# A change to a kernel

A Trainium2 kernel in raw Bass. Each change is traced through the code before it is run; then its result is given, and at the end why.

## The inputs

The reference program's inputs, by name, type and shape:

~~~text
x: float32 [8, 256, 128]
ctx_1024: float32 [8, 256, 128]
mask_BxS2_ik0: int32 [8, 256]
mask_BxSxS2_fk1: float32 [8, 256, 256]
L0_attn_Wq: float32 [128, 128]
L0_attn_Wk: float32 [128, 128]
L0_attn_Wv: float32 [128, 128]
L0_attn_Wo: float32 [128, 128]
L0_xattn_Wq: float32 [128, 128]
L0_xattn_bq: float32 [128]
L0_xattn_Wk: float32 [128, 128]
L0_xattn_bk: float32 [128]
L0_xattn_Wv: float32 [128, 128]
L0_xattn_bv: float32 [128]
L0_xattn_Wo: float32 [128, 128]
L0_xattn_bo: float32 [128]
L0_ffn_w_gate: float32 [512, 128]
L0_ffn_w_up: float32 [512, 128]
L0_ffn_w_down: float32 [128, 512]
L1_attn_norm_w: float32 [4, 128]
L1_attn_norm_b: float32 [4, 128]
L1_attn_in_proj_w: float32 [4, 128, 512]
L1_attn_conv_w: float32 [4, 256, 4]
L1_attn_conv_b: float32 [4, 256]
L1_attn_xproj_w: float32 [4, 256, 96]
L1_attn_dtproj_w: float32 [4, 64, 256]
L1_attn_dtproj_b: float32 [4, 256]
L1_attn_A_log: float32 [4, 256, 16]
L1_attn_skip_D: float32 [4, 256]
L1_attn_out_proj_w: float32 [4, 256, 128]
L1_attn_fn_w: float32 [128]
L1_attn_fn_b: float32 [128]
L1_xattn_w_q: float32 [16, 128, 64]
L1_xattn_w_k: float32 [16, 128, 64]
L1_xattn_w_v: float32 [16, 128, 64]
L1_xattn_w_o: float32 [16, 64, 128]
L1_ffn_router_w: float32 [8, 128]
L1_ffn_router_b: float32 [8]
L1_ffn_expert_w: float32 [8, 128, 128]
L1_ffn_expert_b: float32 [8, 128]
~~~

## The kernel

This version passes the check below. Parts that the changes do not touch are left out, as marked.

~~~python
from contextlib import ExitStack
import concourse.bass as bass
from concourse import mybir
ALU = mybir.AluOpType
ACT = mybir.ActivationFunctionType
AX = mybir.AxisListType
F32 = mybir.dt.float32
BF16 = mybir.dt.bfloat16
I32 = mybir.dt.int32
ds = bass.ds
P = 128
B = 8
L = 256
T = B * L
NT = T // P
CH = 512
HALF = 1024
NH = 16
ROUND = 12582912.0
MASKED = -1.0e30
F = 512
# ... lines 22 to 27 left out
class Chip:
# ... lines 29 to 33 left out
    def sb(self, name, shape, dt=F32):
        return self.ctx.enter_context(self.nc.sbuf_tensor(name, shape, dt))
    def psb(self, bank):
        return self.ps[:, bank, :].bitcast(BF16)
class Stage:
# ... lines 39 to 46 left out
    def sb(self, name, shape, dt=F32):
        return self.ctx.enter_context(self.nc.sbuf_tensor(f"{self.name}_{name}", shape, dt))
    def sem(self, name):
        made = self.whole.enter_context(self.nc.semaphore(f"{self.name}_{name}"))
        self.made.append(made)
        return made
def constants(c):
    nc = c.nc
    c.ident = c.sb("ident", [P, P])
    c.identb = c.sb("identb", [P, P], BF16)
# ... lines 57 to 81 left out
class Norm:
# ... lines 83 to 96 left out
    def on_scalar(self, act):
# ... lines 98 to 103 left out
        for h in range(4):
# ... lines 105 to 107 left out
            act.activation(self.rstd[:, h * CH:(h + 1) * CH], self.lnv[:, h * CH:(h + 1) * CH], ACT.Exp,
                           scale=-0.5).then_inc(rstd_done, 1)
# ... lines 110 to 117 left out
def norm_stage(c, name, src, dst, gain=None, bias=None, add_to=None, prefetch=None, cleared=()):
    nc = c.nc
    with Stage(c, name) as s:
# ... lines 121 to 126 left out
        with nc.Block() as block:
# ... lines 128 to 145 left out
            def _(act):
# ... lines 147 to 150 left out
                for h in range(4):
                    act.wait_ge(var_done, base + h + 1)
                    act.activation(lnv[:, h * CH:(h + 1) * CH], c.ps[:, 4 + h, :], ACT.Ln,
                                   bias=c.eps[:, 0:1]).then_inc(lnv_done, 1)
                    act.wait_ge(lnv_done, base + h + 1)
                    act.activation(rstd[:, h * CH:(h + 1) * CH], lnv[:, h * CH:(h + 1) * CH], ACT.Exp,
                                   scale=-0.5).then_inc(rstd_done, 1)
            @block.vector
            def _(dve):
                for h in range(4):
                    cols = slice(h * CH, (h + 1) * CH)
# ... lines 162 to 170 left out
def opening_stage(c, g):
# ... lines 172 to 176 left out
    NPAIR = NH // 2
    with Stage(c, "la") as s:
# ... lines 179 to 220 left out
        def tokens(b):
            return slice(b * L, (b + 1) * L)
# ... lines 223 to 228 left out
        with nc.Block() as block:
# ... lines 230 to 479 left out
            def _(dve):
# ... lines 481 to 503 left out
                def for_later(b, m):
# ... lines 505 to 516 left out
                    if (b, m) == (2, 3):
                        dve.wait_ge(mask_done, 4)
                        dve.tensor_tensor(c.present[:, :], c.present[:, :], absent[:, :], ALU.mult).then_inc(mask_done, 1)
                    if (b, m) in ((2, 4), (2, 6), (3, 0)):
                        k = ((2, 4), (2, 6), (3, 0)).index((b, m))
                        dve.wait_ge(ffn_in, 48)
                        dve.tensor_reduce(part[:, k:k + 1], ternary_of[k][0], AX.XY if k < 2 else AX.X, ALU.add,
                                          apply_absolute_value=True).then_inc(sums, 1)
                    if (b, m) == (4, 0):
                        dve.wait_ge(mean_done, 1)
                        dve.tensor_scalar(c.wmean[:, :], c.ps[:, W, 0:3], 1.0 / (F * P), 1e-5, ALU.mult, ALU.max).then_inc(step, 1)
                    if (b, m) == (4, 3):
                        dve.wait_ge(step, 1)
                        dve.reciprocal(wscale[:, :], c.wmean[:, :]).then_inc(step, 1)
                    if (b, m) in ((4, 4), (4, 6), (5, 0)):
                        k = ((4, 4), (4, 6), (5, 0)).index((b, m))
                        dve.wait_ge(step, 2)
                        dve.tensor_scalar(row(k, 0), ternary_of[k][0], wscale[:, k:k + 1], ROUND, ALU.mult, ALU.add).then_inc(step, 1)
                    if (b, m) == (5, 6):
                        dve.wait_ge(step, 5)
                        dve.tensor_scalar(wq[:, :, F:2 * F], wq[:, :, 0:F], ROUND, 1.0, ALU.subtract, ALU.min).then_inc(step, 1)
# ... lines 538 to 541 left out
                    if (b, m) == (7, 0):
                        dve.wait_ge(small_in, 16 * 8)
                        dve.tensor_scalar(c.bqk[:, 0:1], c.bqk[:, 0:1], 8.0 ** -0.5, None, ALU.mult).then_inc(qcopied, 1)
                def features(b):
                    p = b % 2
                    dve.wait_ge(exp_done, b + 1)
                    if b >= 2:
                        dve.wait_ge(scores, (b - 1) * NPAIR)
                        dve.wait_ge(qc_done, b - 1)
                        dve.wait_ge(qm_done, NPAIR * (b - 1))
                    dve.scalar_tensor_tensor(out=qk[:, p, :, :].rearrange("p a l -> p (a l)"), in0=c.ps[:, W, :],
                                             scalar=0.0, in1=low[:, :], op0=ALU.max, op1=ALU.add).then_inc(feat, 1)
# ... lines 554 to 556 left out
                    dve.tensor_tensor_scan(cum[:, :], ones[:, :], qk[:, p, 1, :], 0.0, ALU.mult, ALU.add).then_inc(cum_done, 1)
                def invert(b):
                    dve.wait_ge(den_done, b + 1)
                    dve.reciprocal(rec[:, b % 2, :], c.ps[:, W, L:2 * L]).then_inc(rec_done, 1)
                def keep_causal(b, m):
                    j = b * NPAIR + m
                    dve.wait_ge(scores, j + 1)
                    if j >= NPAIR:
                        dve.wait_ge(pv, (j - NPAIR) // 2 + 1)
                    dve.tensor_tensor(sc[:, slots(j), 0:3:2, :],
                                      c.ps[:, banks(j), 0:3 * P].rearrange("p r (a q) -> p r a q", a=3)[:, :, 0:3:2, :],
                                      tri[:, :].unsqueeze(1).unsqueeze(1).broadcast_to([P, 2, 2, P]), ALU.mult).then_inc(sc_dve, 1)
                def divide(b):
# ... lines 570 to 574 left out
                    dve.tensor_tensor(on[:, :], c.ps[:, PV, 0:L], rec[:, p, :], ALU.mult).then_inc(scaled, 1)
                def finish(b):
                    dve.wait_ge(out_done, b + 1)
                    dve.tensor_tensor(c.xT[:, tokens(b)], c.xT[:, tokens(b)], c.ps[:, W, 0:L], ALU.add).then_inc(x_done, 1)
# ... lines 579 to 583 left out
                for b in range(B):
                    for m in range(NPAIR):
# ... lines 586 to 597 left out
                dve.tensor_copy(c.wguT[:, :], c.psb(2)[:, 0:8 * P]).then_inc(qcopied, 1)
                dve.tensor_copy(c.wdT[:, :, :], c.psb(4)[:, 0:4 * P].rearrange("p (t d) -> p t d", t=4)).then_inc(qcopied, 1)
                finish(B - 1)
def cross_attention_stage(c, name, D, masked_rows, weights):
# ... lines 602 to 605 left out
    QB = max(1, OG // 2)
# ... lines 607 to 615 left out
    SCALE = float(D) ** -0.5
# ... lines 617 to 627 left out
    with Stage(c, name) as s:
# ... lines 629 to 647 left out
        (consts, ctx_in, proj, evac, neg_done, km_done, scores, s_free, shifted, max_done,
         exp_done, rec_done, pr_done, turned, pT_done, pv, oT_done, out_done, x_done, member_done) = (s.sem(n) for n in (
            "consts ctx_in proj evac neg_done km_done scores s_free shifted max_done exp_done "
            "rec_done pr_done turned pT_done pv oT_done out_done x_done member_done").split())
        flat = pr[:, :, :, :].rearrange("p a t k -> p (a t k)")
        norm = Norm(c, flat[:, 0:T], flat[:, T:2 * T], pT[:, 0:RT // 2, :, :].rearrange("p a t q -> p (a t q)"))
        def looped(eng, body):
            body(0, 0, True, True, False)
            body(1, 1, True, False, False)
            with eng.Fori(1, B // 2 - 1) as i:
                body(i * 2, 0, False, False, False)
                body(i * 2 + 1, 1, False, False, False)
            body(B - 2, 0, False, False, False)
            body(B - 1, 1, False, False, True)
# ... lines 662 to 666 left out
        def late(n, lag, b, p, first):
            if n >= lag:
                return [(n - lag, b, p, first)] if n - lag < NH else []
            return [] if first else [(n - lag + NH, b - 1, 1 - p, False)]
# ... lines 671 to 681 left out
        with nc.Block() as block:
# ... lines 683 to 691 left out
            def _(pool):
# ... lines 693 to 701 left out
                def body(b, p, fresh, first, last):
                    for n in range(NH):
                        pool.wait_ge(rec_done, b * NH + n + 1)
                        r = n % RP
                        pool.tensor_tensor(pr[:, r, :, :], pr[:, r, :, :],
                                           rec[:, r, :].unsqueeze(2).broadcast_to([P, 2, L]), ALU.mult).then_inc(pr_done, 1)
                looped(pool, body)
            @block.tensor
            def _(pe):
# ... lines 711 to 713 left out
                def project(b, n, first, second):
# ... lines 715 to 721 left out
                    if 6 + n == WO and not first and not second:
                        pe.wait_ge(x_done, b - 1)
                    if n < NQK:
                        w, src = (wq, c.xn) if n < QB else (wk, c.cT)
                        for j in range(min(2, OG)):
                            gr = 2 * (n % QB) + j
                            mm = pe.matmul(bank[:, j * L:(j + 1) * L], w[:, gr * P:(gr + 1) * P],
                                           src[:, ds(b * L, L)], start=True, stop=True)
# ... lines 730 to 736 left out
                def score_pair(b, p, n, first):
# ... lines 738 to 747 left out
                    for t in range(2):
                        for r in range(2):
                            row = slice(64 * r, 64 * r + 64)
# ... lines 751 to 755 left out
                def turn(b, n, first):
# ... lines 757 to 759 left out
                    for kt in range(2):
                        for t in range(2):
                            mm = pe.transpose(c.ps[:, 2 + n % 2, kt * L + t * P:kt * L + (t + 1) * P],
                                              pr[:, n % RP, t, kt * P:(kt + 1) * P], c.ident[:, :])
                    mm.then_inc(turned, 1)
# ... lines 765 to 790 left out
                def out_projection(b, fresh, last):
# ... lines 792 to 794 left out
                    if not fresh:
                        pe.wait_ge(x_done, b - 1)
# ... lines 797 to 804 left out
                def step(b, p, n, first):
                    for a, b_, p_, f in late(n, LAG, b, p, first):
                        turn(b_, a, f)
                    for g, b_, p_, f in groups(n, b, p, first):
                        weigh(b_, p_, g, f)
# ... lines 810 to 819 left out
                looped(pe, body)
# ... lines 821 to 823 left out
            def evacuate_turned(eng, b, n, first):
                eng.wait_ge(turned, b * NH + n + 1)
                if n >= RT or not first:
                    eng.wait_ge(pv, b * NG + (n - RT) // GRP + 1)
                src = c.ps[:, 2 + n % 2, :]
                dst = pT[:, n % RT, :, :].rearrange("p t q -> p (t q)")
                if small:
                    eng.tensor_copy(dst, src).then_inc(pT_done, 1)
                else:
                    eng.activation(dst, src, ACT.Copy).then_inc(pT_done, 1)
            @block.scalar
            def _(act):
                norm.on_scalar(act)
                def evacuate(b, p, n, first, second):
                    act.wait_ge(proj, b * NP + n + 1)
                    bank = c.ps[:, projection_bank(n), :]
                    if n < NQK:
                        scale = SCALE if n < QB else 1.0
                        if n == 0 and not first and not second:
                            act.wait_ge(pv, b * NG - NG)
                        if small:
                            if n == 1:
                                act.activation(mr[:, p, :], c.maskrow[:, ds(b, 1), :].rearrange("p a k -> p (a k)"), ACT.Copy)
                            act.activation(q[:, p, 0, :] if n < QB else k[:, p, :], bank[:, 0:L], ACT.Identity, scale=scale,
                                           bias=c.bqk[:, n:n + 1]).then_inc(evac, 1)
                        else:
                            gr = 2 * (n % QB)
                            act.activation((q if n < QB else k)[:, p, gr:gr + 2, :].rearrange("p j l -> p (j l)"), bank,
                                           ACT.Copy, scale=scale).then_inc(evac, 1)
                        return
                    act.activation(v[:, p, :, :, :].rearrange("p t i (a c) -> p (t i) a c", c=40)[:, :, :, 0:D],
                                   bank[:, 0:L].rearrange("p (i a d) -> p i a d", a=4, d=D),
                                   ACT.Copy).then_inc(evac, 1)
                if small:
                    act.activation(cb[:, :], c.cT[:, 0:L], ACT.Copy).then_inc(ctx_in, 1)
                    act.wait_ge(consts, 4)
                def keys_of_pair(b, p, n):
                    a = head(n)
                    act.activation(km[:, p, n // 2, :], k[:, p, :], ACT.Copy, scale=member[:, a:a + 1]).then_inc(km_done, 1)
# ... lines 863 to 869 left out
                def step(b, p, n, first):
                    if masked_rows:
                        for a, b_, p_, f in late(n, LAG, b, p, first):
                            evacuate_turned(act, b_, a, f)
                def body(b, p, fresh, first, last):
                    for n in range(NH):
# ... lines 876 to 885 left out
                        if n >= RP or not first:
                            act.wait_ge(turned, b * NH + n - RP + 1)
                        act.wait_ge(max_done, b * NH + n + 1)
                        for t in range(2):
                            a = act.activation(pr[:, n % RP, t, :], sm[:, n % 2, t, :], ACT.Exp,
                                               bias=mx[:, n % 2, t:t + 1], scale=-1.0,
                                               accum_out=den[:, n % RP, t:t + 1])
                        a.then_inc(exp_done, 1)
                        if small and n == 4 and not last:
                            act.wait_ge(proj, b * NP + NP)
                            act.activation(cb[:, :], c.cT[:, ds(b * L + L, L)], ACT.Copy).then_inc(ctx_in, 1)
                looped(act, body)
# ... lines 898 to 900 left out
            def _(dve):
                norm.on_vector(dve)
                def maximum(b, p, n, first):
# ... lines 904 to 907 left out
                    if not small:
                        dve.tensor_tensor(sm[:, n % 2, :, :], bank, m[:, ds(b * 2, 2), :], ALU.mult).then_inc(s_free, 1)
                        dve.wait_ge(s_free, b * NH + n + 1)
                    dve.sem_inc(shifted, 1)
                    for t in range(2):
                        a = dve.tensor_tensor_reduce(sm[:, n % 2, t, :], bank[:, t, :] if small else sm[:, n % 2, t, :],
                                                     mr[:, p, :] if small else neg[:, t, :], -1.0, 3.0e38,
                                                     ALU.add, ALU.min, accum_out=mx[:, n % 2, t:t + 1])
                    a.then_inc(max_done, 1)
                def invert(b, n, first):
# ... lines 918 to 920 left out
                    dve.reciprocal(rec[:, n % RP, :], den[:, n % RP, :]).then_inc(rec_done, 1)
                def output_bank(b, u, first):
                    dve.wait_ge(pv, b * NG + (u + 1) * NG // NO)
                    if small:
                        dve.tensor_scalar(oT[:, 0, :], c.ps[:, O0, 0:L], c.bv[:, 0:1], c.present[:, ds(b, 1)],
                                          ALU.add, ALU.mult).then_inc(oT_done, 1)
# ... lines 927 to 929 left out
                def finish(b):
                    dve.wait_ge(out_done, b)
                    cols = c.xT[:, ds(b * L - L, L)]
                    if small:
                        dve.scalar_tensor_tensor(out=cols, in0=c.ps[:, WO, 0:L], scalar=c.bo[:, 0:1], in1=cols,
                                                 op0=ALU.add, op1=ALU.add).then_inc(x_done, 1)
                    else:
                        dve.tensor_tensor(cols, cols, c.ps[:, WO, 0:L], ALU.add).then_inc(x_done, 1)
                if small:
                    dve.wait_ge(consts, 4)
                    dve.tensor_reduce(member[:, :], mine[:, :, :], AX.X, ALU.add).then_inc(member_done, 1)
                else:
                    dve.wait_ge(c.mask1_in, 16)
                def step(b, p, n, first):
                    for a, b_, p_, f in late(n, 1, b, p, first):
                        invert(b_, a, f)
                    if small:
                        for a, b_, p_, f in late(n, LAG, b, p, first):
                            evacuate_turned(dve, b_, a, f)
                    for g, b_, p_, f in groups(n - 1, b, p, first):
                        if (g + 1) % (NG // NO) == 0:
                            output_bank(b_, (g + 1) // (NG // NO) - 1, f)
                def body(b, p, fresh, first, last):
                    if masked_rows:
                        if not first:
                            dve.wait_ge(max_done, b * NH)
                        if fresh and not first:
                            dve.wait_ge(c.masks_in, 16)
                        dve.tensor_scalar(neg[:, :, :], m[:, ds(b * 2, 2), :], 1.0, 1.0e8,
                                          ALU.subtract, ALU.mult).then_inc(neg_done, 1)
                        dve.wait_ge(neg_done, b + 1)
                    for n in range(NH):
                        maximum(b, p, n, first)
                        step(b, p, n, first)
                        if n == LAG + 4 and not first:
                            finish(b)
                looped(dve, body)
                for n in range(NH, NH + LAG + 2):
                    step(B - 1, 1, n, False)
                finish(B)
def ffn_stage(c, g):
# ... lines 971 to 976 stand in the diff
        inv = s.sb("inv", [P, NT])
        s_gate = s.sb("s_gate", [P, NT])
        s_up = s.sb("s_up", [P, NT])
        xr = s.sb("xr", [P, NT, P])
        xq = s.sb("xq", [P, NT, P], BF16)
# ... lines 982 to 1009 stand in the diff
                c.weights.load(sp, g, 0)
            @block.gpsimd
            def _(pool):
                c.weights.prepare(pool, c, 0)
            @block.tensor
            def _(pe):
                norm.on_tensor(pe)
                for a in range(NB):
                    for k in range(TB):
# ... lines 1019 to 1136 stand in the diff
        xb, gq = RANK + 2 * NS, 4
        self.w_in = c.sb("ma_w_in", [P, 2 * DI])
        self.w_gate = c.sb("ma_w_gate", [P, 2, 2, P])
        self.w_tap = c.sb("ma_w_tap", [P, 2, TAPS, DI])
        self.cwb = c.sb("ma_cwb", [P, DI, TAPS])
        self.w_x = c.sb("ma_w_x", [P, 2, 2, xb])
        self.w_dt = c.sb("ma_w_dt", [xb + 1, 2, DI])
        self.w_out = c.sb("ma_w_out", [P, 2, 2, P])
        self.dD = c.sb("ma_dD", [P, 2, 2, P])
        self.A = c.sb("ma_A", [P, 2, 2, gq, 4])
        self.vec = c.sb("ma_vec", [P, 2, 6])
        self.weights_in, self.tap_w, self.dd_done = (
            c.whole.enter_context(c.nc.semaphore(f"ma_{n}")) for n in ("weights_in", "tap_w", "dd_done"))
    def load(self, sp, g, i):
        b, xb, gq, e32 = i % 2, RANK + 2 * NS, 4, 32
        done = self.weights_in
        if i >= 1:
            sp.wait_ge(self.tap_w, 3 * i)
            sp.wait_ge(done, self.LOADS * i)
        sp.dma_start(self.w_in[:, :], g["m_in"][i]).then_inc(done, 16)
        sp.dma_start(self.cwb[:, :, :], g["m_cw"][i].rearrange("(a c) t -> a c t", a=1).broadcast_to([P, DI, TAPS])).then_inc(done, 16)
        sp.dma_start(self.vec[:, b, 2:3], g["m_nw"][i].rearrange("(p a) -> p a", a=1)).then_inc(done, 16)
        sp.dma_start(self.vec[:, b, 3:4], g["m_nb"][i].rearrange("(p a) -> p a", a=1)).then_inc(done, 16)
        sp.dma_start(self.vec[:, b, 0:2], g["m_cb"][i].rearrange("(h p) -> p h", p=P),
# ... lines 1161 to 1173 left out
    def prepare(self, pool, c, i):
# ... lines 1175 to 1179 left out
        pool.tensor_tensor(self.w_tap[:, b, :, :], self.w_in[:, 0:DI].unsqueeze(1).broadcast_to([P, TAPS, DI]),
                           self.cwb[:, :, :].rearrange("p c t -> p t c"), ALU.mult).then_inc(self.tap_w, 1)
        for h in range(2):
            pool.tensor_scalar(self.dD[:, b, h, :].rearrange("p (q e) -> p q e", q=gq),
                               c.ident[:, :].rearrange("p (e q) -> p q e", q=gq),
                               self.vec[:, b, 4 + h:5 + h], None, ALU.mult).then_inc(self.dd_done, 1)
def mamba_stage(c, g):
    nc = c.nc
    XB = RANK + 2 * NS
    QUARTERS = 4
# ... lines 1190 to 1206 left out
    with Stage(c, "ma") as s:
# ... lines 1208 to 1229 left out
        names = ("consts a_exp a_done centred squared var_done lnv_done rstd_done scaled "
                 "hn_done u_ps u_done z_ps z_done x_ps xp_done dt_ps abs_done exp_done ln_done dt_done dtu_done first_set "
                 "bc_out bt_in ct_in dt_out0 dt_out1 dt_in0 dt_in1 dtu_in0 dtu_in1 da_done dbu_done scan_done "
                 "c_vector c_pool y_done gated out_ps resid kv_w_in kv_ps kv_done kv_out0 kv_out1").split()
        (consts, a_exp, a_done, centred, squared, var_done, lnv_done, rstd_done, scaled,
         hn_done, u_ps, u_done, z_ps, z_done, x_ps, xp_done, dt_ps, abs_done, exp_done, ln_done, dt_done, dtu_done, first_set,
         bc_out, bt_in, ct_in, dt_out0, dt_out1, dt_in0, dt_in1, dtu_in0, dtu_in1, da_done, dbu_done, scan_done,
         c_vector, c_pool, y_done, gated, out_ps, resid, kv_w_in, kv_ps, kv_done, kv_out0, kv_out1) = (s.sem(n) for n in names)
# ... lines 1238 to 1241 left out
        KV_K = 32
# ... lines 1243 to 1246 left out
        def kv_store(sp, j):
# ... lines 1248 to 1253 left out
            else:
                half, t = divmod(j - KV_K, 16)
                dst = c.values_d[t, :, half * CH:(half + 1) * CH]
            sp.dma_start(dst, src).then_inc(kv_out[j % 2], 16)
        def unit(f, h):
            return (2 * f + h) % 3
        def cols(f):
            q = f % QUARTERS
            return slice(q * CH, (q + 1) * CH)
# ... lines 1263 to 1272 left out
        def wait_item(eng, k):
            if on_vector(k):
                eng.wait_ge(c_vector, n_vector(k) + 1)
            else:
                eng.wait_ge(c_pool, n_pool(k) + 1)
        def wait_batch(eng, k0):
            eng.wait_ge(c_vector, n_vector(k0 + 4))
            eng.wait_ge(c_pool, n_pool(k0 + 4))
        with nc.Block() as block:
            @block.sync
            def _(sp):
                kv_weight(sp, 0)
                for f in range(-1, NF):
# ... lines 1286 to 1303 left out
                    for k, (dst, done) in enumerate(((Bt, bt_in), (Ct, ct_in))):
                        sp.dma_start(dst[:, d, :, :].rearrange("p o t -> p (o t)"),
                                     bc_d[d, k * NS:(k + 1) * NS, :].rearrange("(a n o) t -> a n (o t)", a=1, o=NO)
                                     .broadcast_to([E32, NI, NO * CH])).then_inc(done, 16)
# ... lines 1308 to 1314 left out
                    for h in range(2):
# ... lines 1316 to 1319 left out
                        for dst, src, done in ((dtuR, dtu_d, dtu_in[h]), (dtR, dt_d, dt_in[h])):
                            sp.dma_start(dst[:, unit(F, h), :, :].rearrange("p q t -> p (q t)"),
                                         src[d, h].rearrange("(e a q) t -> e a (q t)", a=1, q=GQ)
                                         .broadcast_to([E32, NI, GQ * CH])).then_inc(done, 16)
# ... lines 1324 to 1329 left out
            def _(pool):
# ... lines 1331 to 1341 left out
                def rates(i):
                    pool.wait_ge(a_exp, i + 1)
                    pool.tensor_scalar(A[:, i % 2, :, :, :], A[:, i % 2, :, :, :], -1.0, -1.0e-20, ALU.mult, ALU.min).then_inc(a_done, 1)
                def times_b(k):
# ... lines 1346 to 1350 left out
                    if k >= SLOTS and k % 4 == 0:
                        pool.wait_ge(y_done, (k - SLOTS) // 4 + 1)
                    pool.tensor_tensor(hs[:, k % SLOTS, :, :],
                                       dtuR[:, unit(f, h), q, :].unsqueeze(1).broadcast_to([P, 2, CH]),
                                       rows(Bt, k), ALU.mult).then_inc(dbu_done, 1)
                def times_c(k):
# ... lines 1357 to 1359 left out
                    pool.tensor_tensor(hs[:, k % SLOTS, :, :], hs[:, k % SLOTS, :, :], rows(Ct, k), ALU.mult).then_inc(c_pool, 1)
                def dt_times_u(F):
                    for h in range(2):
                        pool.wait_ge(dt_done, 2 * F + h + 1)
                        pool.tensor_tensor(dtu[:, h, :], dt[:, h, :], u[:, F % 2, h, :], ALU.mult).then_inc(first_set, 1)
# ... lines 1365 to 1383 left out
            def _(pe):
# ... lines 1385 to 1414 left out
                def sum_y(f, j):
# ... lines 1416 to 1422 left out
                    mm.then_inc(y_done, 1)
# ... lines 1424 to 1441 left out
                def centre(G):
                    if G >= QUARTERS:
                        pe.wait_ge(resid, G - QUARTERS + 1)
                    pe.matmul(c.ps[:, PB, :], c.centre[:, :], xm[:, cols(G)], start=True, stop=True).then_inc(centred, 1)
# ... lines 1446 to 1506 left out
            def _(act):
                def decay(k):
# ... lines 1509 to 1518 left out
                    for a in range(2):
                        no = 2 * np_ + a
                        e = act.activation(c.ps[:, 2 * (k % 2) + a, :], dtR[:, unit(f, h), q, :], ACT.Exp,
                                           scale=A[:, (f // QUARTERS) % 2, h, q, no:no + 1])
                    e.then_inc(da_done, 1)
                def kv_copy(j, bank):
# ... lines 1525 to 1527 left out
                    act.activation(kv[:, j % 2, :], c.ps[:, bank, :], ACT.Copy).then_inc(kv_done, 1)
# ... lines 1529 to 1531 left out
                def inv_std(G):
                    act.wait_ge(var_done, G + 1)
                    act.activation(rstd[:, :], c.ps[:, PA, :], ACT.Ln, bias=c.eps[:, 0:1]).then_inc(lnv_done, 1)
                    act.wait_ge(lnv_done, G + 1)
                    act.activation(rstd[:, :], rstd[:, :], ACT.Exp, scale=-0.5).then_inc(rstd_done, 1)
                def affine(G):
# ... lines 1538 to 1540 left out
                    act.activation(hn[:, :], sq[:, :], ACT.Identity, scale=vec[:, b, 2:3], bias=vec[:, b, 3:4]).then_inc(hn_done, 1)
                def silus(F):
                    b = (F // QUARTERS) % 2
                    act.preload_act_table_set("silu_and_others")
                    for h, bank in ((0, PA), (1, PB)):
                        act.wait_ge(u_ps, 2 * F + h + 1)
                        act.activation(u[:, F % 2, h, :], c.ps[:, bank, :], ACT.Silu, bias=vec[:, b, h:h + 1]).then_inc(u_done, 1)
                    for h, bank in ((0, Y[1]), (1, PA)):
                        act.wait_ge(z_ps, 2 * F + h + 1)
                        act.activation(z[:, F % 3, h, :], c.ps[:, bank, :], ACT.Silu).then_inc(z_done, 1)
                    act.preload_act_table_set("natural_log_exp_and_others")
                def x_rows(F):
# ... lines 1553 to 1555 left out
                    act.activation(xp[0:XB, :], c.ps[0:XB, PB, :], ACT.Copy).then_inc(xp_done, 1)
# ... lines 1557 to 1564 left out
                def exponential(F):
                    act.wait_ge(abs_done, F + 1)
                    act.activation(dtu[:, :, :], dtu[:, :, :], ACT.Exp, scale=-1.0).then_inc(exp_done, 1)
                def logarithm(F):
                    act.wait_ge(exp_done, F + 1)
                    act.activation(dtu[:, :, :], dtu[:, :, :], ACT.Ln, bias=c.one[:, 0:1]).then_inc(ln_done, 1)
# ... lines 1571 to 1573 left out
                act.preload_act_table_set("natural_log_exp_and_others")
# ... lines 1575 to 1616 left out
            def _(dve):
# ... lines 1618 to 1628 left out
                def gate(f, h):
# ... lines 1630 to 1671 left out
def expert_stage(c):
    nc = c.nc
    xn = c.xn
    with Stage(c, "moe") as s:
# ... lines 1676 to 1679 left out
        before = s.sb("before", [P, NE, NE])
# ... lines 1681 to 1688 left out
        consts, logits, step, exp_done, picked, turned, pT_done, spread, masked, used, acc = (s.sem(x) for x in (
# ... lines 1690 to 1698 left out
        with nc.Block() as block:
# ... lines 1700 to 1758 left out
            def _(act):
                norm.on_scalar(act)
                for a in range(4):
                    act.wait_ge(routed, a + 1)
                    act.activation(pT[:, a * CH:(a + 1) * CH], c.ps[0:NE, 4 + a, :], ACT.Identity,
                                   bias=c.rb[:, 0:1]).then_inc(biased, 1)
# ... lines 1765 to 1776 left out
            def _(dve):
# ... lines 1778 to 1817 left out
                for gt in range(2):
                    cols = slice(gt * HALF, (gt + 1) * HALF)
                    dve.tensor_tensor(c.xT[:, cols], c.xT[:, cols], pair(2 + gt), ALU.add).then_inc(out_done, 1)
def store_stage(c, g):
    nc = c.nc
    with Stage(c, "store") as s:
        o = s.sb("o", [P, NT, P])
        turned, copied, stored = s.sem("turned"), s.sem("copied"), s.sem("stored")
# ... lines 1826 to 1848 left out
        c.ps = ctx.enter_context(nc.psum_tensor("ps", [P, 8, CH], F32))
        c.xT = c.sb("xT", [P, T])
# ... lines 1851 to 1861 left out
            c.wmean = c.sb("wmean", [P, 3])
# ... lines 1863 to 1873 left out
            c.wguT = c.sb("wguT", [P, 2 * F], BF16)
            c.wdT = c.sb("wdT", [P, 4, P], BF16)
# ... lines 1876 to 1941 left out
~~~

## The check

Each version is built for the chip and then run in the instruction-level simulator with its race detector on. The run must end, and the outputs must be finite and agree with the reference within bounds. A version can fail by a data race, a semaphore race, a deadlock, NaN or inf, wrong values, a read of memory that it has not written, or a refusal by the build. The simulator fills memory that was never written with NaN and refuses most reads of bytes that still belong to an earlier tile.

## Change 1, to the kernel above

~~~diff
--- before.py
+++ after.py
@@ -971,6 +971,7 @@
     nc = c.nc
     TB = CH // P
     NB = NT // TB
+    NPAIR = NT // 2
     with Stage(c, "ffn") as s:
         top = s.sb("top", [P, NT])
         unit = s.sb("unit", [P, NT])
@@ -982,28 +983,19 @@
         xqT = s.sb("xqT", [P, T], BF16)
         gate = s.sb("gate", [P, 2, F])
         hid = s.sb("hid", [P, 2, F])
-        ht = s.sb("ht", [P, 2, 4])
+        ht = s.sb("ht", [P, 2, 4, 2])
         hr = s.sb("hr", [P, 2, F])
-        hq = s.sb("hq", [P, 2, F], BF16)
         hqT = s.sb("hqT", [P, 2, 4, P], BF16)
         y = s.sb("y", [P, 2, P])
         less = s.sb("less", [P, 1])
         (turned, top_done, unit_done, xr_done, xq_done, xq_turned, xqT_done, gu, gate_done, hid_done, ht_top, ht_unit,
-         ht_inv, hr_done, hq_done, hq_turned, hqT_done, down, y_done, y_turned, x_done, less_set) = (s.sem(n) for n in (
+         ht_inv, ht_out, hr_done, hr_turned, hqT_done, down, y_done, y_turned, x_done, less_set) = (s.sem(n) for n in (
             "turned top_done unit_done xr_done xq_done xq_turned xqT_done gu gate_done hid_done ht_top ht_unit "
-            "ht_inv hr_done hq_done hq_turned hqT_done down y_done y_turned x_done less_set").split())
+            "ht_inv ht_out hr_done hr_turned hqT_done down y_done y_turned x_done less_set").split())
         norm = Norm(c, *(s.sb(n, [P, T]) for n in ("sq", "lnv", "rstd")))
-        FIRST, LAST = 4, NT
-        def looped(eng, step):
-            for t in range(FIRST):
-                step(t, t % 2, t)
-            with eng.Fori(FIRST // 2, LAST // 2) as i:
-                for p in range(2):
-                    step(i * 2 + p, p, FIRST)
-            for t in range(LAST, LAST + 3):
-                step(t, t % 2, t)
-        def has(n, lag):
-            return n >= lag and n - lag < NT
+        DOWN, OUT = 5, 6
+        def turn_bank(t):
+            return 4 + 3 * (t % 2)
         with nc.Block() as block:
             @block.sync
             def _(sp):
@@ -1019,118 +1011,168 @@
                         t = a * TB + k
                         mm = pe.transpose(c.ps[:, a, k * P:(k + 1) * P], c.xn[:, t * P:(t + 1) * P], c.ident[:, :])
                     mm.then_inc(turned, 1)
-                for a in range(NB):
+                def turn_tokens(a):
                     pe.wait_ge(xq_done, a + 1)
                     for k in range(TB):
                         t = a * TB + k
                         mm = pe.transpose(c.psb(4 + a)[:, k * P:(k + 1) * P], xq[:, t, :], c.identb[:, :])
                     mm.then_inc(xq_turned, 1)
-                pe.wait_ge(xqT_done, NB)
-                def step(t, p, n):
-                    if has(n, 0):
-                        if n >= 2:
-                            pe.wait_ge(hid_done, t - 1)
-                        pe.matmul(c.ps[:, p, :], xqT[:, ds(t * P, P)], c.wguT[:, 0:F], start=True, stop=True).then_inc(gu, 1)
-                        pe.matmul(c.ps[:, 2 + p, :], xqT[:, ds(t * P, P)], c.wguT[:, F:2 * F],
+                def gate_up(t):
+                    pe.wait_ge(xqT_done, t // TB + 1)
+                    if t < 2:
+                        pe.wait_ge(xr_done, 2 * t + 2)
+                    else:
+                        pe.wait_ge(hid_done, t - 1)
+                    for i in range(2):
+                        pe.matmul(c.ps[:, 2 * (t % 2) + i, :], xqT[:, t * P:(t + 1) * P], c.wguT[:, i * F:(i + 1) * F],
                                   start=True, stop=True).then_inc(gu, 1)
-                    if has(n, 2):
+                def turn_hidden(t):
+                    pe.wait_ge(hr_done, t + 1)
+                    pe.wait_ge(xqT_done, NB)
+                    if t >= 2:
                         pe.wait_ge(hqT_done, t - 1)
-                        if n >= 3:
-                            pe.wait_ge(y_done, t - 2)
+                    for k in range(4):
+                        mm = pe.transpose(c.ps[:, turn_bank(t), k * P:(k + 1) * P], hr[:, t % 2, k * P:(k + 1) * P], c.ident[:, :])
+                    mm.then_inc(hr_turned, 1)
+                def down_projection(j):
+                    if j >= 1:
+                        pe.wait_ge(y_done, 2 * j)
+                    for t in (2 * j, 2 * j + 1):
+                        pe.wait_ge(hqT_done, t + 1)
                         for k in range(4):
-                            mm = pe.matmul(c.ps[:, 5, 0:P], hqT[:, p, k, :], c.wdT[:, k, :], start=(k == 0), stop=(k == 3))
-                        mm.then_inc(down, 1)
-                    if has(n, 3):
-                        pe.wait_ge(y_done, t - 2)
-                        if n >= 4:
-                            pe.wait_ge(x_done, t - 3)
-                        pe.transpose(c.ps[:, 6, 0:P], y[:, 1 - p, :], c.ident[:, :]).then_inc(y_turned, 1)
-                    if has(n, 1):
-                        pe.wait_ge(hq_done, t)
-                        if n >= 2:
-                            pe.wait_ge(hqT_done, t - 1)
-                        for k in range(4):
-                            mm = pe.transpose(c.psb(4)[:, k * P:(k + 1) * P], hq[:, 1 - p, k * P:(k + 1) * P], c.identb[:, :])
-                        mm.then_inc(hq_turned, 1)
-                looped(pe, step)
+                            mm = pe.matmul(c.ps[:, DOWN, (t % 2) * P:(t % 2 + 1) * P], hqT[:, t % 2, k, :], c.wdT[:, k, :],
+                                           start=(k == 0), stop=(k == 3))
+                    mm.then_inc(down, 1)
+                def turn_output(j):
+                    if j >= 1:
+                        pe.wait_ge(x_done, j)
+                    for t in (2 * j, 2 * j + 1):
+                        pe.wait_ge(y_done, t + 1)
+                        mm = pe.transpose(c.ps[:, OUT, (t % 2) * P:(t % 2 + 1) * P], y[:, t % 2, :], c.ident[:, :])
+                    mm.then_inc(y_turned, 1)
+                turn_tokens(0)
+                turn_tokens(1)
+                gate_up(0)
+                turn_tokens(2)
+                turn_tokens(3)
+                gate_up(1)
+                for j in range(NPAIR + 1):
+                    if j + 1 < NPAIR:
+                        gate_up(2 * j + 2)
+                        gate_up(2 * j + 3)
+                    if j >= 1:
+                        down_projection(j - 1)
+                    if j < NPAIR:
+                        turn_hidden(2 * j)
+                        turn_hidden(2 * j + 1)
+                    if j >= 1:
+                        turn_output(j - 1)
             @block.scalar
             def _(act):
                 norm.on_scalar(act)
-                for a in range(NB):
+                def tokens(a):
                     act.wait_ge(xq_turned, a + 1)
                     act.activation(xqT[:, a * CH:(a + 1) * CH], c.psb(4 + a)[:, 0:CH], ACT.Copy).then_inc(xqT_done, 1)
+                def gates(t):
+                    act.wait_ge(gu, t * 2 + 1)
+                    if t >= 2:
+                        act.wait_ge(hid_done, t - 1)
+                    act.activation(gate[:, t % 2, :], c.ps[:, 2 * (t % 2), :], ACT.Silu, scale=s_gate[:, t:t + 1]).then_inc(gate_done, 1)
+                def hidden(t):
+                    act.wait_ge(hr_turned, t + 1)
+                    if t >= 2:
+                        act.wait_ge(down, t // 2)
+                    act.activation(hqT[:, t % 2, :, :].rearrange("p k q -> p (k q)"), c.ps[:, turn_bank(t), :],
+                                   ACT.Identity, bias=less[:, 0:1]).then_inc(hqT_done, 1)
+                def outputs(j):
+                    act.wait_ge(down, j + 1)
+                    act.wait_ge(ht_out, j + 1)
+                    if j >= 1:
+                        act.wait_ge(y_turned, j)
+                    for t in range(2):
+                        act.activation(y[:, t, :], c.ps[:, DOWN, t * P:(t + 1) * P], ACT.Copy,
+                                       scale=ht[:, j % 2, 3, t:t + 1]).then_inc(y_done, 1)
+                act.preload_act_table_set("silu_and_others")
+                tokens(0)
+                tokens(1)
+                act.wait_ge(unit_done, 4)
+                gates(0)
+                tokens(2)
+                tokens(3)
+                gates(1)
                 act.wait_ge(less_set, 1)
-                def step(t, p, n):
-                    if has(n, 0):
-                        act.wait_ge(gu, t * 2 + 1)
-                        if n >= 2:
-                            act.wait_ge(hid_done, t - 1)
-                        act.activation(gate[:, p, :], c.ps[:, p, :], ACT.Silu, scale=s_gate[:, ds(t, 1)]).then_inc(gate_done, 1)
-                    if has(n, 1):
-                        act.wait_ge(hr_done, t)
-                        if n >= 3:
-                            act.wait_ge(hq_turned, t - 2)
-                        act.activation(hq[:, 1 - p, :], hr[:, 1 - p, :], ACT.Identity, bias=less[:, 0:1]).then_inc(hq_done, 1)
-                    if has(n, 1):
-                        act.wait_ge(hq_turned, t)
-                        if n >= 3:
-                            act.wait_ge(down, t - 2)
-                        act.activation(hqT[:, 1 - p, :, :].rearrange("p k q -> p (k q)"), c.psb(4)[:, 0:F],
-                                       ACT.Copy).then_inc(hqT_done, 1)
-                    if has(n, 2):
-                        act.wait_ge(down, t - 1)
-                        if n >= 4:
-                            act.wait_ge(y_turned, t - 3)
-                        act.activation(y[:, p, :], c.ps[:, 5, 0:P], ACT.Copy, scale=ht[:, p, 3:4]).then_inc(y_done, 1)
-                looped(act, step)
+                act.wait_ge(unit_done, 8)
+                for j in range(NPAIR + 1):
+                    if j + 1 < NPAIR:
+                        gates(2 * j + 2)
+                        gates(2 * j + 3)
+                    if j >= 1:
+                        outputs(j - 1)
+                    if j < NPAIR:
+                        hidden(2 * j)
+                        hidden(2 * j + 1)
             @block.vector
             def _(dve):
                 norm.on_vector(dve)
                 dve.memset(less[:, :], -ROUND).then_inc(less_set, 1)
-                for a in range(NB):
-                    dve.wait_ge(turned, a + 1)
-                    dve.tensor_reduce(top[:, a * TB:(a + 1) * TB], c.ps[:, a, :].rearrange("p (t d) -> p t d", t=TB),
-                                      AX.X, ALU.max, apply_absolute_value=True).then_inc(top_done, 1)
-                dve.wait_ge(top_done, NB)
-                dve.tensor_scalar(unit[:, :], top[:, :], 1e-5, 1.0 / 127.0, ALU.max, ALU.mult).then_inc(unit_done, 1)
-                dve.wait_ge(unit_done, 1)
-                dve.reciprocal(inv[:, :], unit[:, :]).then_inc(unit_done, 1)
-                dve.tensor_scalar(s_gate[:, :], unit[:, :], c.wmean[:, 0:1], None, ALU.mult).then_inc(unit_done, 1)
-                dve.tensor_scalar(s_up[:, :], unit[:, :], c.wmean[:, 1:2], None, ALU.mult).then_inc(unit_done, 1)
-                dve.wait_ge(unit_done, 4)
-                for a in range(NB):
-                    tiles = slice(a * TB, (a + 1) * TB)
-                    dve.tensor_tensor(xr[:, tiles, :], c.ps[:, a, :].rearrange("p (t d) -> p t d", t=TB),
-                                      inv[:, tiles].unsqueeze(2).broadcast_to([P, TB, P]), ALU.mult).then_inc(xr_done, 1)
-                for a in range(NB):
-                    tiles = slice(a * TB, (a + 1) * TB)
-                    dve.wait_ge(xr_done, a + 1)
-                    dve.tensor_scalar(xq[:, tiles, :], xr[:, tiles, :], ROUND, ROUND, ALU.add, ALU.subtract).then_inc(xq_done, 1)
-                def step(t, p, n):
-                    if has(n, 0):
+                def quantise(half):
+                    chunks = range(2 * half, 2 * half + 2)
+                    for a in chunks:
+                        dve.wait_ge(turned, a + 1)
+                        dve.tensor_reduce(top[:, a * TB:(a + 1) * TB], c.ps[:, a, :].rearrange("p (t d) -> p t d", t=TB),
+                                          AX.X, ALU.max, apply_absolute_value=True).then_inc(top_done, 1)
+                    tt = slice(half * NT // 2, (half + 1) * NT // 2)
+                    dve.wait_ge(top_done, 2 * half + 2)
+                    dve.tensor_scalar(unit[:, tt], top[:, tt], 1e-5, 1.0 / 127.0, ALU.max, ALU.mult).then_inc(unit_done, 1)
+                    dve.wait_ge(unit_done, 4 * half + 1)
+                    dve.reciprocal(inv[:, tt], unit[:, tt]).then_inc(unit_done, 1)
+                    dve.tensor_scalar(s_gate[:, tt], unit[:, tt], c.wmean[:, 0:1], None, ALU.mult).then_inc(unit_done, 1)
+                    dve.tensor_scalar(s_up[:, tt], unit[:, tt], c.wmean[:, 1:2], None, ALU.mult).then_inc(unit_done, 1)
+                    dve.wait_ge(unit_done, 4 * half + 4)
+                    for a in chunks:
+                        tiles = slice(a * TB, (a + 1) * TB)
+                        dve.tensor_tensor(xr[:, tiles, :], c.ps[:, a, :].rearrange("p (t d) -> p t d", t=TB),
+                                          inv[:, tiles].unsqueeze(2).broadcast_to([P, TB, P]), ALU.mult).then_inc(xr_done, 1)
+                    for a in chunks:
+                        tiles = slice(a * TB, (a + 1) * TB)
+                        dve.wait_ge(xr_done, a + 1)
+                        dve.tensor_scalar(xq[:, tiles, :], xr[:, tiles, :], ROUND, ROUND, ALU.add, ALU.subtract).then_inc(xq_done, 1)
+                def add_output(j):
+                    dve.wait_ge(y_turned, j + 1)
+                    cols = c.xT[:, 2 * j * P:2 * (j + 1) * P]
+                    dve.tensor_tensor(cols, cols, c.ps[:, OUT, 0:2 * P], ALU.add).then_inc(x_done, 1)
+                quantise(0)
+                quantise(1)
+                for j in range(NPAIR):
+                    b = j % 2
+                    for t in (2 * j, 2 * j + 1):
                         dve.wait_ge(gate_done, t + 1)
                         dve.wait_ge(gu, t * 2 + 2)
-                        dve.scalar_tensor_tensor(out=hid[:, p, :], in0=c.ps[:, 2 + p, :], scalar=s_up[:, ds(t, 1)],
-                                                 in1=gate[:, p, :], op0=ALU.mult, op1=ALU.mult).then_inc(hid_done, 1)
-                    if has(n, 3):
-                        dve.wait_ge(y_turned, t - 2)
-                        cols = c.xT[:, ds(t * P - 3 * P, P)]
-                        dve.tensor_tensor(cols, cols, c.ps[:, 6, 0:P], ALU.add).then_inc(x_done, 1)
-                    if has(n, 0):
+                        if t >= 2:
+                            dve.wait_ge(hr_done, t - 1)
+                        dve.scalar_tensor_tensor(out=hid[:, t % 2, :], in0=c.ps[:, 2 * (t % 2) + 1, :], scalar=s_up[:, t:t + 1],
+                                                 in1=gate[:, t % 2, :], op0=ALU.mult, op1=ALU.mult).then_inc(hid_done, 1)
+                    for t in (2 * j, 2 * j + 1):
                         dve.wait_ge(hid_done, t + 1)
-                        dve.tensor_reduce(ht[:, p, 0:1], hid[:, p, :], AX.X, ALU.max, apply_absolute_value=True).then_inc(ht_top, 1)
-                        dve.wait_ge(ht_top, t + 1)
-                        dve.tensor_scalar(ht[:, p, 1:2], ht[:, p, 0:1], 1e-5, 1.0 / 127.0, ALU.max, ALU.mult).then_inc(ht_unit, 1)
-                        dve.wait_ge(ht_unit, t + 1)
-                        dve.reciprocal(ht[:, p, 2:3], ht[:, p, 1:2]).then_inc(ht_inv, 1)
-                        if n >= 2:
-                            dve.wait_ge(y_done, t - 1)
-                        dve.tensor_scalar(ht[:, p, 3:4], ht[:, p, 1:2], c.wmean[:, 2:3], None, ALU.mult)
-                        dve.wait_ge(ht_inv, t + 1)
-                        if n >= 2:
-                            dve.wait_ge(hq_done, t - 1)
-                        dve.tensor_scalar(hr[:, p, :], hid[:, p, :], ht[:, p, 2:3], ROUND, ALU.mult, ALU.add).then_inc(hr_done, 1)
-                looped(dve, step)
+                        dve.tensor_reduce(ht[:, b, 0, t % 2:t % 2 + 1], hid[:, t % 2, :], AX.X, ALU.max,
+                                          apply_absolute_value=True).then_inc(ht_top, 1)
+                    dve.wait_ge(ht_top, 2 * j + 2)
+                    dve.tensor_scalar(ht[:, b, 1, :], ht[:, b, 0, :], 1e-5, 1.0 / 127.0, ALU.max, ALU.mult).then_inc(ht_unit, 1)
+                    if j >= 2:
+                        add_output(j - 2)
+                    dve.wait_ge(ht_unit, j + 1)
+                    dve.reciprocal(ht[:, b, 2, :], ht[:, b, 1, :]).then_inc(ht_inv, 1)
+                    if j >= 2:
+                        dve.wait_ge(y_done, 2 * j - 2)
+                    dve.tensor_scalar(ht[:, b, 3, :], ht[:, b, 1, :], c.wmean[:, 2:3], None, ALU.mult).then_inc(ht_out, 1)
+                    dve.wait_ge(ht_inv, j + 1)
+                    for t in (2 * j, 2 * j + 1):
+                        if j >= 1:
+                            dve.wait_ge(hr_turned, t - 1)
+                        dve.tensor_scalar(hr[:, t % 2, :], hid[:, t % 2, :], ht[:, b, 2, t % 2:t % 2 + 1], ROUND,
+                                          ALU.mult, ALU.add).then_inc(hr_done, 1)
+                add_output(NPAIR - 2)
+                add_output(NPAIR - 1)
 class RecurrentWeights:
     LOADS = 21 * 16
     def __init__(self, c):
~~~

### Trace

1. The diff, in order.
- `NPAIR = NT // 2` = 8 is added, with NT = 16, TB = 4, NB = 4.
- `ht` becomes [P, 2, 4, 2] and `hq` goes. `hq_done` and `hq_turned` are replaced by `ht_out` and `hr_turned`.
- `looped`/`has` go. `DOWN, OUT = 5, 6` and `turn_bank` (4 or 7) arrive.
- TensorE: `turn_tokens`, `gate_up` (banks 0,1 or 2,3), `turn_hidden` (fp32, banks 4/7), `down_projection` and `turn_output` by pair.
- ScalarE: a table preload, then `tokens`, `gates`, `hidden` (straight from PSUM to `hqT`) and `outputs`.
- VectorE: `quantise` by halves, `add_output` by pair, and a pairwise `ht` chain.

2. Names and space. The tuple holds 22 names and the string holds the same 22 in the same order, so each is bound to its own semaphore. `hq` frees 2 × 512 × 2 = 2048 bytes per partition and `ht` grows from 32 to 64 bytes, so space shrinks.

3. Quantising by halves. half=0 takes chunks 0,1 and `tt` = 0:8; half=1 takes chunks 2,3 and `tt` = 8:16. `top_done` waits are 2 and 4. `unit_done` runs 1..4, then 5..8. The wait `4 * half + 1` for half 1 is 5, and 4 was already waited for, so it can only mean the second `unit` write. The waits of 4 and 8 cover `inv`, `s_gate` and `s_up`. `xr_done` and `xq_done` keep one increment per chunk.

4. Can `gate_up(0)` overwrite banks VectorE still reads? Banks 0,1 are read by the reduce and by the `xr` product of chunks 0,1. `wait_ge(xr_done, 2 * t + 2)` is 2 for t=0, which closes banks 0,1, and 4 for t=1, which closes banks 2,3. `xqT_done` >= 1 covers columns 0:512 for t=0..3; t=4 asks for 2, t=15 for 4.

5. Can `turn_tokens(0)` hit bank 4 while the norm reads it? The printed norm pattern reads `c.ps[:, 4 + h, :]` for the Ln. `xq_done` 1 follows `turned` 1 and 2, made from the normalised chunks, and TensorE has issued all four `turned` transposes before. The waits around those transposes are in unprinted lines and are not altered.

6. The opening as a deadlock question. TensorE: tokens 0, tokens 1, gate_up(0), tokens 2, tokens 3, gate_up(1). ScalarE: `tokens(0)`, `tokens(1)`, `unit_done` 4, `gates(0)` on `gu` 1, `tokens(2)`, `tokens(3)`, `gates(1)` on `gu` 3. VectorE finishes both halves needing only `turned`. Each wait is fed by something earlier, so this part advances. `gates(0)` and `gates(1)` use `s_gate` columns 0,1 from half 0; later columns follow `wait_ge(unit_done, 8)`.

7. Banks 0..3 in the loop. `gate_up(2)` waits for `hid_done` 1. That `hid` waited for `gate_done` 1 and `gu` 2, so both the ScalarE read of bank 0 and the VectorE read of bank 1 are over. t=15 waits for 14, which is `hid(13)`, same banks 2,3. The `gate` slot is guarded by the same count.

8. `hid` and `hr`. `hid(t)` waits for `hr_done` t-1, so `hr(t-2)`, the last reader of that slot, is done. `hr(t)` waits for `hr_turned` t-1, so the transposes of slot t-2 are done: t=2 needs 1, t=15 needs 14. `turn_hidden(t)` waits for `hr_done` t+1.

9. Banks 4 and 7. The first writes wait for `xqT_done` 4, after which ScalarE has left banks 4..7. Later, `hqT_done` t-1 means `hidden(t-2)` read the bank: t=2 needs 1, t=15 needs 14. Banks 5 and 6 are first written later on the same queue, behind that wait; matmuls complete in program order by the TensorE page of the Trainium skill.

10. Does dropping `hq` change values? Previously ROUND was subtracted before a bf16 transpose; now `hr`, about 12582912 plus an integer up to 127, goes through an fp32 transpose. The integer fits the 24 fp32 significand bits. The Trainium skill's PSUM page says transposes write the input dtype uncast, and with one non-zero product per output a sum is exact too. ScalarE computes in fp32, adds -ROUND, and integers within ±127 are exact in bf16. Four 128-column fp32 blocks fill 2048 bytes, one bank. Data, `c.ident` and output are all fp32. The layout is feature by token, block k at k*P, as `hqT[:, t % 2, k, :]` expects.

11. `hqT` and `down`. `down` now rises once a pair. `hidden(t)` waits for `t // 2`: t=2 and 3 need 1, so pair 0's matmuls are done; t=15 needs 7, pair 6. `down_projection(j)` waits for `hqT_done` 2j+1, then 2j+2. No slot is reused early.

12. Two groups share bank 5: columns 0:128 and 128:256. Does the second `start` spoil the first? The first group has issued its `k == 3` matmul before the second starts, and `start` clears bits, not data, so the finished sum stays. `y_done` 2j guards the refill: j=1 needs 2, j=7 needs 14.

13. `y`, `OUT`, `xT`. `outputs(j)` waits for `y_turned` j before rewriting both slots. `turn_output(j)` waits for `y_done` 2j+1 and 2j+2, and for `x_done` j before bank 6. `add_output(j)` covers 256 columns of `xT`, equal to `OUT, 0:2 * P`. The loop adds pairs 0..5 at j=2..7; 6 and 7 follow, so all eight are added.

14. `ht`. The reduce outputs wait for `ht_top` 2j+2, the unit for `ht_unit` j+1, the inverse for `ht_inv` j+1. Row 3 of slot b was read by `outputs(j-2)`, whose last count is 2j-2, exactly the wait. ScalarE reads it after `ht_out` j+1. Row 1 is rewritten at j after row 3's operation of j-2 read it; VectorE is strict FIFO, and `hr_done` 2j-1 was waited for on a later operation than that one. Row 2's last reader at j-2 has `hr_done` 2j-2, also waited for.

15. Cycle check on a middle trip, VectorE j=4. `hid(8)` needs `gate_done` 9, from ScalarE trip 3, fed by `gate_up(8)` on TensorE trip 3, needing `hid_done` 7, VectorE trip 3. `add_output(2)` needs `y_turned` 3, from TensorE trip 3, behind `turn_hidden(7)` needing `hr_done` 8 (VectorE trip 3) and `outputs(2)` (ScalarE trip 3). `outputs(2)` needs `down` 3 (TensorE trip 3, fed by `hqT_done` 6 from ScalarE trip 2), `ht_out` 3 and `y_turned` 2 (trip 2). All point backwards.
At the tail, TensorE trip 8 runs `down_projection(7)` on `hqT_done` 16 and `y_done` 14; ScalarE trip 8 runs `outputs(7)` on `down` 8 and `y_turned` 7; `turn_output(7)` needs `x_done` 7, from `add_output(6)`, which needs only `y_turned` 7 from trip 7. It ends.

16. Preload. `silu_and_others` is a name `silus` already loads. Copy and Identity are cheap fillers found in every set by the ScalarE page of the Trainium skill, so no function after it needs another set. `less` is waited for through `less_set` before the first `hidden`.

17. Semaphore races: every ffn semaphore visible in the diff is raised by one compute engine, in its queue order, so no wait can be met by another's increments.

18. Weighing: no fault was found. The riskiest new access is the fp32 transpose of `hr` into banks 4/7 with a single ROUND subtraction on evacuation. `pe.wait_ge(xqT_done, NB)` with `pe.wait_ge(hqT_done, t - 1)` closes its bank reuse, and exact fp32 pass-through closes its values. The forecast is a pass.

Verdict before the run: it passes the check (chance of passing: 90 in 100).

### Result

The version passed the check. It also gave the right result on a Trainium2 chip.

## Why change 1 passed

A near version failed with a data race:

~~~text
RaceCondition: Single-core race (core 0)
WRITE(ffn_hid) without proper synchronization with prior op READ(ffn_hid) which is DVE instruction #961, but this WRITE is only synchronized with DVE instructions through #959.
Prior Instruction I-6120 : DVE TensorScalarPtr wait:S[ffn_ht_inv]>=1 out=[dt.float32@ffn_hr_set:[[1024, 128], [1, 512]]] in=[dt.float32@ffn_hid_set:[[1024, 128], [1, 512]], dt.float32@ffn_ht_set+4:[[16, 128], [1, 1]], 12582912] op0=AluOpType.mult reverse0=False op1=AluOpType.add reverse1=False apply_transpose=False is_tensor_scalar_addr=False is_scalar_tensor_tensor=False is_tensor_tensor_scan=False negate_second_output=False  update:S[ffn_hr_done]++1
[cut]
~~~

From that version to this one:

~~~diff
--- before.py
+++ after.py
@@ -1149,4 +1149,6 @@
                         dve.wait_ge(gate_done, t + 1)
                         dve.wait_ge(gu, t * 2 + 2)
+                        if t >= 2:
+                            dve.wait_ge(hr_done, t - 1)
                         dve.scalar_tensor_tensor(out=hid[:, t % 2, :], in0=c.ps[:, 2 * (t % 2) + 1, :], scalar=s_up[:, t:t + 1],
                                                  in1=gate[:, t % 2, :], op0=ALU.mult, op1=ALU.mult).then_inc(hid_done, 1)
~~~

The place that could most easily have broken is the two-slot `hid` buffer. `hr(t-2)` reads slot `t % 2`, and `hid(t)` then rewrites it on the same engine. The Trainium skill's VectorE page says that issue order does not make a same-engine read-after-write safe; the message shows that the checker asks for a wait in this write-after-read too. The line that keeps it right is `dve.wait_ge(hr_done, t - 1)`.

The near version lacks exactly that wait. Its message names the prior READ: `ffn_hid` at offset 0, `ffn_ht_set+4` (b=0, row 2, column 0) and wait `ffn_ht_inv` >= 1, so it is `hr(0)`, #961. The WRITE is likely `hid(2)`, whose remaining waits are `gate_done` 3 and `gu` 6. These lead back only to `hid` increments, and synchronisation reached only #959.

In the earlier kernel the order came through VectorE's own waits of step t-1 (`hid_done`, `ht_top`, `ht_unit`, `ht_inv`, all raised by instructions issued after `hr(t-2)`), and also through ScalarE. Step t-1 ran `act.wait_ge(hr_done, t)` with its own t, that is count t-1, before `gates` of step t raised `gate_done`. The change issues `gates(2*j+2)` and `gates(2*j+3)` ahead of `hidden(2*j)`, so `gate_done` no longer carries that order, and VectorE now works by pairs, so that without the added line it has no wait of its own between `hr(t-2)` and `hid(t)` that covers the read; here the direct wait supplies it.

This version also gave the right result on the chip; the near version on a chip is not run.

The trace in hindsight. Step 8 decided it: it pairs `hid(t)` with the read in `hr(t-2)` and closes it with `hr_done` t-1, the line the near version lacks. Recounting t=2 gives 1, and t=15 gives 14.

Step 7 rightly finds that `gate_done` and `hid_done` protect the banks and `gate`. It does not mention that the earlier kernel's `gate_done` had also carried `hr_done`, and step 18 names the `hr` transpose as riskiest instead of this slot.

Step 5 rests partly on left-out lines, the waits around the `turned` transposes. The result settles that doubt for the check, together with the exact fp32 transpose of step 10 and the tail of step 15.

To carry over. When a change moves one engine's work ahead of a wait, as `gates` moved ahead of `hidden`, or regroups VectorE's own steps, as the pairs did here, list which slot reuses on VectorE had been ordered through that wait or through VectorE's own waits in between, and check that each still has a wait that covers the last reader, or an explicit drain.
